# A change to a kernel

A Trainium2 kernel in Tile for eight cores. Each change is traced through the code before it is run; then its result is given, and at the end why.

## The inputs

From the reference program:

~~~python
kernel_name = 'mk_decoder_preln_d1_seqx_r4_ea51df'
~~~

The reference program's inputs, by name, type and shape, before any split over the cores:

~~~text
x: bfloat16 [4, 1024, 256]
ctx_1024: bfloat16 [4, 64, 256]
L0_attn_W_qkv: bfloat16 [256, 768]
L0_attn_b_qkv: bfloat16 [768]
L0_attn_W_out: bfloat16 [256, 256]
L0_attn_b_out: bfloat16 [256]
L0_xattn_Wq: bfloat16 [256, 256]
L0_xattn_bq: bfloat16 [256]
L0_xattn_Wk: bfloat16 [256, 256]
L0_xattn_bk: bfloat16 [256]
L0_xattn_Wv: bfloat16 [256, 256]
L0_xattn_bv: bfloat16 [256]
L0_xattn_Wo: bfloat16 [256, 256]
L0_xattn_bo: bfloat16 [256]
L0_ffn_W_fc: bfloat16 [1024, 256]
L0_ffn_ln_w: bfloat16 [1024]
L0_ffn_ln_b: bfloat16 [1024]
L0_ffn_W_proj: bfloat16 [256, 1024]
~~~

## The kernel

This version passes the check below. Lines that stand in the diff are not repeated here, as marked.

~~~python
import numpy as np
import concourse.bass as bass
from concourse import mybir
F32 = mybir.dt.float32
BF16 = mybir.dt.bfloat16
ACTF = mybir.ActivationFunctionType
ALU = mybir.AluOpType
AXX = mybir.AxisListType.X
P = 128
E = 256
H = 16
# ... lines 12 to 21 stand in the diff
    base = arm.logical - arm.logical % 8
    src = logical_to_physical_core_id(base + src_rank, arm.node_id_4)
    dst = logical_to_physical_core_id(base + dst_rank, arm.node_id_4)
    pa = PhysicalAddress.from_phys(dst, node_id=arm.node_id_4)
    return pa.pnc, pa.rid, get_dma_mask_from_physical(src, dst)
def kernel(tc, ins, outs):
    from contextlib import ExitStack
    with ExitStack() as st:
        build(tc, ins, outs[0], st)
def build(tc, ins, out, st):
    nc = tc.nc
    V, A, T, G = nc.vector, nc.scalar, nc.tensor, nc.gpsimd
    cpool = st.enter_context(tc.tile_pool(name="const", bufs=1))
    wpool = st.enter_context(tc.tile_pool(name="work", bufs=2))
    ppool = st.enter_context(tc.tile_pool(name="probs", bufs=8))
    psS = st.enter_context(tc.tile_pool(name="psS", bufs=2, space=bass.MemoryType.PSUM))
    psO = st.enter_context(tc.tile_pool(name="psO", bufs=1, space=bass.MemoryType.PSUM))
    psX = st.enter_context(tc.tile_pool(name="psX", bufs=1, space=bass.MemoryType.PSUM))
    psM = st.enter_context(tc.tile_pool(name="psM", bufs=2, space=bass.MemoryType.PSUM))
    def misc(shape, dt=F32):
        return psM.tile(shape, dt, name="misc")
    def bigp(shape):
        return psS.tile(shape, F32, name="S")
# ... lines 45 to 75 stand in the diff
    V.memset(mhalf[:], -0.5)
    ones_row = const([1, P], BF16, "ones_row")
    V.memset(ones_row[:], 1.0)
    ones_b = const([P, P], BF16, "ones_b")
# ... lines 80 to 91 stand in the diff
        ve = wpool.tile([P, n], F32, name="ln_ve")
        V.tensor_scalar(ve[:], var, LN_EPS, None, ALU.add)
# ... lines 94 to 183 stand in the diff
        tp = misc([P, 2, E], BF16)
        for o in range(2):
            for k in range(2):
                T.transpose(tp[:, k, o * P:(o + 1) * P], src[:, o, k * P:(k + 1) * P], ident)
        V.tensor_copy(dst[:], tp[:])
        return dst
    def prep_x():
        lr = const([P, 2, P], BF16, "lr")
        sc = const([P, 2], F32, "bsc")
        V.tensor_scalar(sc[:], cols[:, 0:2], 1.0 / 16.0, None, ALU.mult)
        for k in range(2):
            V.tensor_scalar(lr[:, k, :], ones_b[:], sc[:, k:k + 1], None, ALU.mult)
        yield
        bp = misc([P, E])
        for k in range(2):
            T.matmul(bp[:], lhsT=lr[:, k, :], rhs=wout[:, k, :], start=(k == 0), stop=False)
        T.matmul(bp[:], lhsT=ones_row[:], rhs=rows[:, 1, :], start=False, stop=True)
        b1 = const([P, E], F32, "b1")
        V.tensor_copy(b1[:], bp[:])
        W["b1"] = b1
        yield
        ctxT = const([P, 2, 2, 64], BF16, "ctxT")
        ctp = misc([P, 2, 64], BF16)
        for k in range(2):
            T.transpose(ctp[:, k, :], ctxt[:, k * P:(k + 1) * P], cst[0:64, 0:64])
        V.tensor_copy(ctxT[:], ctp[:].unsqueeze(2).to_broadcast([P, 2, 2, 64]))
        yield
        wkT = transpose_w(wk2, "wkT")
        yield
        K2m = const([P, 2, 8, 64], BF16, "K2m")
        k2 = misc([P, 2, 64])
        for c in range(2):
            for k in range(2):
                T.matmul(k2[:, c, :], lhsT=wkT[:, k, c * P:(c + 1) * P], rhs=ctxT[:, k, 0, :],
                         start=(k == 0), stop=(k == 1))
        k2s = const([P, 2, 64], BF16, "k2s")
        V.tensor_copy(k2s[:], k2[:])
        for c in range(2):
            V.tensor_tensor(K2m[:, c], k2s[:, c, :].unsqueeze(1).to_broadcast([P, 8, 64]),
                            cst[:, 128:136].unsqueeze(2).to_broadcast([P, 8, 64]), ALU.mult)
        yield
        W["A"] = const([P, 2, 2, 512], BF16, "A2")
        for c in range(2):
            for k in range(2):
                ap = misc([P, 512])
                T.matmul(ap[:], lhsT=wq2[:, c, k * P:(k + 1) * P], rhs=K2m[:, c].rearrange("p h m -> p (h m)"),
                         start=True, stop=True)
                V.tensor_copy(W["A"][:, k, c, :], ap[:])
                yield
        cb = misc([P, 8])
        for pr in range(8):
            c, g = pr // 4, pr % 4
            T.matmul(cb[:, pr:pr + 1], lhsT=K2m[:, c, 2 * g:2 * g + 2, :], rhs=cols[:, 4 + c:5 + c],
                     start=True, stop=True)
        ecb = const([P, 8], F32, "ecb")
        A.activation(ecb[:], cb[:], ACTF.Exp, scale=0.25)
        yield
        wvT = transpose_w(wv2, "wvT")
        yield
        v2 = misc([P, E])
        for k in range(2):
            T.matmul(v2[:], lhsT=ctxT[:, k, :, :], rhs=wvT[:, k, :], start=(k == 0), stop=(k == 1))
        v2v = v2[:].rearrange("p (pr two d) -> p pr two d", two=2, d=16)
        for i in range(2):
            hs = slice(64 * i, 64 * i + 64)
            V.tensor_tensor(V2x[hs, :, i, 0:16], v2v[hs, :, i, :],
                            ecb[hs].unsqueeze(2).to_broadcast([64, 8, 16]), ALU.mult)
            V.tensor_copy(V2x[hs, :, i, 16:17], ecb[hs].unsqueeze(2))
        yield
        W["woT"] = transpose_w(wo2, "woT")
        yield
        bp = misc([1, E])
        for k in range(2):
            T.matmul(bp[:], lhsT=cols[:, 2 + k:3 + k], rhs=W["woT"][:, k, :], start=(k == 0), stop=False)
        T.matmul(bp[:], lhsT=ones_row[0:1, 0:1], rhs=rows[:, 2, :], start=False, stop=True)
        W["b2"] = const([1, E], BF16, "b2")
        V.tensor_copy(W["b2"][:], bp[:])
# ... lines 261 to 368 stand in the diff
        V.reciprocal(r[:], Ov[:, :, 16])
        ao = wpool.tile([P, E], BF16, name="ao")
        V.tensor_tensor(ao[:].rearrange("p (h d) -> p h d", d=16), Ov[:, :, 0:16],
                        r[:].unsqueeze(2).to_broadcast([P, H, D]), ALU.mult)
        return ao
    def evac(dst, src, tail):
        if tail:
            A.activation(dst, src, ACTF.Copy)
        else:
            V.tensor_copy(dst, src)
    def transpose_act(src, name, tail):
        tp = misc([P, 2, P], BF16)
        for k in range(2):
            T.transpose(tp[:, k, :], src[:, k * P:(k + 1) * P], ident)
        dst = wpool.tile([P, 2, P], BF16, name=name)
        evac(dst[:], tp[:], tail)
        return dst
    def ln_stats(src):
        bs = wpool.tile([P, 6], F32, name="c_bs")
        mv = wpool.tile([P, 2], F32, name="c_mv")
        V.bn_stats(bs[:], src)
        V.bn_aggr(mv[:], bs[:])
        return mv, rstd_pool(mv[:, 1:2], 1)
    def ln_norm(src, mv, rs):
        xn = wpool.tile([P, E], BF16, name="c_xn")
        V.tensor_scalar(xn[:], src, mv[:, 0:1], rs[:], ALU.subtract, ALU.mult)
        return xn
    xn3T = [const([P, 2, P], BF16, f"xn3T{b}") for b in range(4)]
    x2c = [const([P, E], F32, f"x2c{b}") for b in range(4)]
    yout = [const([P, E], BF16, f"yout{b}") for b in range(4)]
    def chain(b, O):
        tail = b == 3
        ao = normalise(O)
        while "xb" not in W:
            yield
        X = psX.tile([P, E], F32, name="X")
        T.matmul(X[:], lhsT=ident, rhs=xb[:, b, :], start=True, stop=False, skip_group_check=True)
        yield
        aoT = transpose_act(ao, "aoT", tail)
        yield
        for k in range(2):
            T.matmul(X[:], lhsT=aoT[:, k, :], rhs=wout[:, k, :], start=False, stop=(k == 1), skip_group_check=True)
        mv, rs = ln_stats(X[:])
        yield
        xn = ln_norm(X[:], mv, rs)
        while "A" not in W:
            yield
        yield
        xn2T = transpose_act(xn, "xn2T", tail)
        yield
        while "b2" not in W:
            yield
        W["x", b] = (xn2T, X)
        while ("O2", b) not in W:
            yield
        yield
        O2 = W["O2", b]
        ao2 = normalise(O2)
        yield
        ao2T = transpose_act(ao2, "ao2T", False)
        yield
        for k in range(2):
            T.matmul(X[:], lhsT=ao2T[:, k, :], rhs=W["woT"][:, k, :], start=False, stop=(k == 1),
# ... lines 432 to 442 stand in the diff
            T.transpose(tp[:, k, :], xn3[:, k * P:(k + 1) * P], ident)
# ... lines 444 to 449 stand in the diff
        S = bigp([P, 8, P])
        for pr in range(8):
            c, g = pr // 4, pr % 4
            for k in range(2):
                T.matmul(S[:, pr, :], lhsT=W["A"][:, k, c, g * P:(g + 1) * P], rhs=xn2T[:, k, :],
                         start=(k == 0), stop=(k == 1))
        T.matmul(X[:], lhsT=ones_row[:], rhs=W["b2"][:], start=False, stop=False, skip_group_check=True)
        Stile["x", b] = S
    def x_exp(b):
        pt = wpool.tile([P, 8, P], BF16, name="pt2")
        A.activation(pt[:], Stile.pop(("x", b))[:], ACTF.Exp, scale=0.25)
        return pt
    def x_PV(b, pt):
        O2 = misc([P, 512])
        for pr in range(8):
            T.matmul(O2[:, pr * 34:(pr + 1) * 34], lhsT=pt[:, pr, :], rhs=V2x[:, pr, :, :],
                     start=(pr == 0), stop=True, skip_group_check=True)
        W["O2", b] = O2
    def ffn(b):
        Gt = wpool.tile([P, 8, P], BF16, name="G")
        G2 = wpool.tile([P, 8, P], BF16, name="G2")
        S = bigp([P, 8, P])
        for hf in range(2):
# ... lines 473 to 479 stand in the diff
        yield
        for hf in range(2):
            hs = slice(hf * 4, hf * 4 + 4)
# ... lines 483 to 489 stand in the diff
                     skip_group_check=True)
        yield
        sm = wpool.tile([P, 3], F32, name="sm")
        V.tensor_scalar(sm[:], y[:, 256:259], 1.0 / HID, None, ALU.mult)
        var = wpool.tile([P, 1], F32, name="var")
        V.scalar_tensor_tensor(var[:], sm[:, 0:1], sm[:, 1:2], sm[:, 2:3], ALU.mult, ALU.add)
# ... lines 496 to 501 stand in the diff
    every = [const([P, 8, E], BF16, f"every{b}") for b in range(4)]
    ov = out[:, :, :].flatten_outer_dims().rearrange("(r p t) d -> p r t d", r=8, t=4)
    def send(cc, blocks, sem):
        for arm in tc.SwitchCoreId([mybir.EngineType.Pool, mybir.EngineType.SP], n=128):
            r = arm.logical % 8
            pid, rid, mask = peer(arm, r, 0)
            for b in blocks:
                cc.remote_dma(every[b][:, r, :], yout[b][:], remote_sem=cc.sems[sem],
                              pid=pid, routing_id=rid, dma_engine_mask=mask)
            if r == 0:
                n = len(blocks) * sum(bin(peer(arm, s, 0)[2]).count("1") for s in range(8))
# ... lines 513 to 526 stand in the diff
        pt = ppool.tile([P, 8, P], BF16, name="pt")
# ... lines 528 to 540 stand in the diff
            next(g)
            return True
        except StopIteration:
            return False
    class Lane:
        def __init__(self):
            self.q = []
        def add(self, g):
            self.q.append(g)
        def pump(self, n):
            while self.q and n > 0:
                if step(self.q[0]):
                    n -= 1
                else:
                    self.q.pop(0)
        def run(self):
            while self.q:
                self.pump(1)
    def qmasks(u):
        for c in range(2):
# ... lines 561 to 618 stand in the diff
                if i >= 16 and i % 16 == 9:
                    stream.append(("x", i // 16 - 1))
            stream.append(("x", 3))
            def j_S(job):
                if job[0] == "t":
                    emit_S(job[1])
                else:
                    while job not in W:
                        la.pump(1)
                    x_S(job[1])
            fs = [ffn(b) for b in range(3)]
            for n, job in enumerate(stream):
                i = job[1]
                is_t = job[0] == "t"
                pt = emit_exp(i) if is_t else x_exp(i)
                if job == ("t", 63):
                    emit_PV(i, pt)
                    la.run()
                    c3 = chain(3, Ob[3])
# ... lines 638 to 643 stand in the diff
                if n + 2 < len(stream) and stream[n + 2] != ("x", 3):
                    j_S(stream[n + 2])
                if is_t:
                    emit_PV(i, pt)
                else:
                    x_PV(i, pt)
                if not is_t:
                    continue
                b = i // 16
# ... lines 653 to 662 stand in the diff
            step(c3)
            step(fs[0])
            step(c3)
            step(fs[0])
            step(fs[2])
            step(c3)
            step(fs[1])
            while step(c3):
                pass
            f3 = ffn(3)
            step(f3)
# ... lines 674 to 680 stand in the diff
~~~

## The check

Each version is built for the chip and then run in the instruction-level simulator with its race detector on. The run must end, and the outputs must be finite and agree with the reference within bounds. A version can fail by a data race, a semaphore race, a deadlock, NaN or inf, wrong values, a read of memory that it has not written, or a refusal by the build. The simulator fills memory that was never written with NaN and refuses most reads of bytes that still belong to an earlier tile. Tile gives a tile its slot at its first write; tiles of one tag take their slots in the order in which the code first writes them, while other ready work may be reordered; a deadlock over slots is found when the kernel is built.

## Change 1, to the kernel above

~~~diff
--- before.py
+++ after.py
@@ -12,10 +12,15 @@
 D = 16
 HID = 1024
 LN_EPS = 1e-5
+ALL8 = ("core_a", "core_b", "hbm")
 def input_shard_spec():
     return {
-        "x": (("core_a", "core_b"), None, None),
+        "x": (("core_a", "core_b"), "hbm", None),
         "ctx_1024": (("core_a", "core_b"), None, None),
+        "L0_ffn_W_fc": (ALL8, None),
+        "L0_ffn_W_proj": (None, ALL8),
+        "L0_ffn_ln_w": (ALL8,),
+        "L0_ffn_ln_b": (ALL8,),
     }
 def peer(arm, src_rank, dst_rank):
     from concourse.libnrt import PhysicalAddress, get_dma_mask_from_physical, logical_to_physical_core_id
@@ -45,31 +50,28 @@
     def const(shape, dt, name):
         return cpool.tile(shape, dt, name=name)
     A.preload_act_table_set("natural_log_exp_and_others")
-    x = ins["x"][0]
-    xv = x.rearrange("(s p t) d -> p s t d", s=2, t=4)
-    xu = [const([P, 2, E], BF16, f"xu{u}") for u in range(4)]
-    hm = np.zeros((P, 128 + 8 + 4), np.float32)
+    xv = ins["x"][0].rearrange("(p t) d -> p t d", t=4)
+    xt = [const([P, n, E], BF16, f"xt{i}") for i, n in enumerate((1, 1, 2))]
+    xs = [xt[0][:, 0, :], xt[1][:, 0, :], xt[2][:, 0, :], xt[2][:, 1, :]]
+    hm = np.zeros((P, 136), np.float32)
     hm[:, :128] = np.eye(P)
     for p in range(P):
         hm[p, 128 + p // 16] = 1.0
-        hm[p, 136 + (p % 64) // 16] = 1.0
     import ml_dtypes
     cst_d = nc.inline_tensor(hm.astype(ml_dtypes.bfloat16), name="cst_d")
-    cst = const([P, 140], BF16, "cst")
+    cst = const([P, 136], BF16, "cst")
     ident = cst[:, 0:128]
     wq = ins["L0_attn_W_qkv"][:, :].rearrange("(k p) n -> p k n", p=P)
     wqkv = [const([P, 2, E], BF16, f"wqkv{i}") for i in range(3)]
-    nc.sync.dma_start(out=xu[0][:], in_=xv[:, :, 0, :])
+    rows = const([1, 3, E], BF16, "rows")
+    nc.sync.dma_start(out=xt[0][:], in_=xv[:, 0:1, :])
     A.dma_start(out=wqkv[0][:], in_=wq[:, :, 0:256])
     nc.sync.dma_start(out=cst[:], in_=cst_d[:, :])
+    A.dma_start(out=rows[:, 0, :], in_=ins["L0_attn_b_qkv"][0:256].unsqueeze(0))
+    nc.sync.dma_start(out=xt[1][:], in_=xv[:, 1:2, :])
     A.dma_start(out=wqkv[1][:], in_=wq[:, :, 256:512])
-    rows = const([1, 3, E], BF16, "rows")
-    A.dma_start(out=rows[:, 0, :], in_=ins["L0_attn_b_qkv"][0:256].unsqueeze(0))
+    nc.sync.dma_start(out=xt[2][:], in_=xv[:, 2:4, :])
     nc.sync.dma_start(out=wqkv[2][:], in_=wq[:, :, 512:768])
-    for u in range(1, 4):
-        nc.sync.dma_start(out=xu[u][:], in_=xv[:, :, u, :])
-    half_pe = T.partition_id() % 2
-    half_sp = nc.sync.partition_id() % 2
     epsc = const([P, 1], F32, "epsc")
     V.memset(epsc[:], LN_EPS)
     mhalf = const([P, 2], F32, "mhalf")
@@ -80,12 +82,15 @@
     V.memset(ones_b[:], 1.0)
     ones_f = const([P, P], F32, "ones_f")
     V.memset(ones_f[:], 1.0)
-    Vx = [const([P, 2, H, 17], BF16, f"Vx{u}") for u in range(4)]
-    for u in range(4):
-        V.memset(Vx[u][:, :, :, 16:17], 16.0)
+    KV = [const([P, 2, 528], BF16, f"KV{g}") for g in range(4)]
+    for g in range(2):
+        V.memset(KV[g][:, :, 256:528].rearrange("p s (h e) -> p s h e", e=17)[:, :, :, 16:17], 16.0)
+    def Kap(t, c):
+        return KV[t // 2][:, t % 2, c * P:(c + 1) * P]
+    def Vap(t):
+        return KV[t // 2][:, t % 2, 256:528].rearrange("p (h e) -> p h e", e=17)
     mask8 = const([P, 8, P], BF16, "mask8")
-    KT = [const([P, 2, E], BF16, f"KT{u}") for u in range(4)]
-    xnT = [const([P, 2, 2, P], BF16, f"xnT{u}") for u in range(4)]
+    xnT = [const([P, 2, P], BF16, f"xnT{u}") for u in range(4)]
     Qm = [const([P, 2, 8, P], BF16, f"Qm{u}") for u in range(4)]
     QT = [const([P, 2, P], BF16, f"QT{u}") for u in range(4)]
     def rstd_pool(var, n):
@@ -94,90 +99,73 @@
         rs = wpool.tile([P, n], F32, name="ln_rs")
         G.tensor_tensor(rs[:], ve[:], mhalf[:, :n], ALU.pow)
         return rs
-    def unit_stats(u):
-        mv = wpool.tile([P, 2, 2], F32, name="u_mv")
-        for s in range(2):
-            bs = wpool.tile([P, 6], F32, name="u_bs")
-            V.bn_stats(bs[:], xu[u][:, s, :])
-            V.bn_aggr(mv[:, s, :], bs[:])
-        return mv
-    def unit_norm(u, mv, rs):
-        xn = wpool.tile([P, 2, E], BF16, name="u_xn")
-        for s in range(2):
-            V.tensor_scalar(xn[:, s, :], xu[u][:, s, :], mv[:, s, 0:1], rs[:, s:s + 1], ALU.subtract, ALU.mult)
+    def stats(t, mv):
+        bs = wpool.tile([P, 6], F32, name="u_bs")
+        V.bn_stats(bs[:], xs[t])
+        V.bn_aggr(mv, bs[:])
+    def rstd_act(mv, n):
+        lg = wpool.tile([P, n], F32, name="u_lg")
+        A.activation(lg[:], mv, ACTF.Ln, bias=epsc[:])
+        rs = wpool.tile([P, n], F32, name="u_rs")
+        A.activation(rs[:], lg[:], ACTF.Exp, scale=-0.5)
+        return rs
+    def unit_norm(t, mean, rs):
+        xn = wpool.tile([P, E], BF16, name="u_xn")
+        V.tensor_scalar(xn[:], xs[t], mean, rs, ALU.subtract, ALU.mult)
         return xn
-    def unit_T(xn, k):
+    def unit_T(t, xn):
         tp = misc([P, 2, P], BF16)
-        for s in range(2):
-            T.transpose(tp[:, s, :], xn[:, s, k * P:(k + 1) * P], ident)
-        return tp
-    def unit_q(u, q):
+        for k in range(2):
+            T.transpose(tp[:, k, :], xn[:, k * P:(k + 1) * P], ident)
+        V.tensor_copy(xnT[t][:], tp[:])
+    def unit_q_bias(q):
+        for c in range(2):
+            T.matmul(q[:, c * P:(c + 1) * P], lhsT=rows[0:1, 0, c * P:(c + 1) * P], rhs=ones_row[:],
+                     start=(c == 0), stop=False, skip_group_check=True)
+    def unit_q(t, q):
         for c in range(2):
             for k in range(2):
-                T.matmul(q[:, c * P:(c + 1) * P], lhsT=wqkv[0][:, k, c * P:(c + 1) * P],
-                         rhs=xnT[u][:, k, bass.ds(half_pe, 1), :], start=(k == 0), stop=False)
-            T.matmul(q[:, c * P:(c + 1) * P], lhsT=rows[0:1, 0, c * P:(c + 1) * P], rhs=ones_row[:],
-                     start=False, stop=True)
-    def unit_k(u, kk, c):
-        for k in range(2):
-            T.matmul(kk[:, c * 256:(c + 1) * 256], lhsT=wqkv[1][:, k, c * P:(c + 1) * P],
-                     rhs=xnT[u][:, k].rearrange("p s q -> p (s q)"), start=(k == 0), stop=(k == 1))
-    def unit_v(u):
-        v = misc([P, 2, E])
-        for s in range(2):
+                T.matmul(q[:, c * P:(c + 1) * P], lhsT=wqkv[0][:, k, c * P:(c + 1) * P], rhs=xnT[t][:, k, :],
+                         start=False, stop=(k == 1), skip_group_check=True)
+    def unit_k(t, kk):
+        for c in range(2):
             for k in range(2):
-                T.matmul(v[:, s, :], lhsT=xnT[u][:, k, s, :], rhs=wqkv[2][:, k, :], start=(k == 0), stop=(k == 1))
-        V.tensor_copy(Vx[u][:, :, :, 0:16], v[:].rearrange("p s (h d) -> p s h d", d=16))
+                T.matmul(kk[:, c * P:(c + 1) * P], lhsT=wqkv[1][:, k, c * P:(c + 1) * P], rhs=xnT[t][:, k, :],
+                         start=(k == 0), stop=(k == 1))
+    def unit_v(t):
+        v = misc([P, E])
+        for k in range(2):
+            T.matmul(v[:], lhsT=xnT[t][:, k, :], rhs=wqkv[2][:, k, :], start=(k == 0), stop=(k == 1))
+        V.tensor_copy(Vap(t)[:, :, 0:16], v[:].rearrange("p (h d) -> p h d", d=16))
     def qmask(u, c, j):
         hs = slice(j * 4, j * 4 + 4)
         V.tensor_tensor(Qm[u][:, c, hs, :], QT[u][:, c, :].unsqueeze(1).to_broadcast([P, 4, P]),
                         mask8[:, hs, :], ALU.mult)
-    def unit(u, mv):
-        rs = rstd_pool(mv[:, :, 1], 2)
-        yield
-        xn = unit_norm(u, mv, rs)
-        yield
-        for k in range(2):
-            tp = unit_T(xn, k)
-            V.tensor_copy(xnT[u][:, k], tp[:])
-        yield
-        kk = misc([P, 512])
-        for c in range(2):
-            unit_k(u, kk, c)
-        V.tensor_copy(KT[u][:].rearrange("p c q -> p (c q)"), kk[:])
-        yield
-        unit_v(u)
-        yield
-        q = misc([P, 256])
-        unit_q(u, q[:])
-        V.tensor_copy(QT[u][:].rearrange("p c q -> p (c q)"), q[:])
-        yield
     def load_w(name):
         t = const([P, 2, E], BF16, "w_" + name)
         nc.sync.dma_start(out=t[:], in_=ins[name][:, :].rearrange("(k p) n -> p k n", p=P))
         return t
+    fcs = const([P, E], BF16, "fcs")
+    nc.sync.dma_start(out=fcs[:], in_=ins["L0_ffn_W_fc"][:, :])
+    pjs = const([P, 2, P], BF16, "pjs")
+    nc.sync.dma_start(out=pjs[:], in_=ins["L0_ffn_W_proj"][:, :].rearrange("(k p) h -> p k h", p=P))
+    wout = load_w("L0_attn_W_out")
     ctxt = const([64, E], BF16, "ctxt")
     nc.sync.dma_start(out=ctxt[:], in_=ins["ctx_1024"][0])
     wk2 = load_w("L0_xattn_Wk")
+    wq2 = load_w("L0_xattn_Wq")
     wv2 = load_w("L0_xattn_Wv")
-    wout = load_w("L0_attn_W_out")
-    xres = const([P, 4, E], BF16, "xres")
-    nc.sync.dma_start(out=xres[:], in_=xv[:, bass.ds(half_sp, 1), :, :])
-    wq2 = load_w("L0_xattn_Wq")
     wo2 = load_w("L0_xattn_Wo")
-    wfc = const([P, 8, E], BF16, "wfc")
-    nc.sync.dma_start(out=wfc[:], in_=ins["L0_ffn_W_fc"][:, :].rearrange("(p t) d -> p t d", t=8))
-    wpj = const([P, 2, HID], BF16, "wpj")
-    nc.sync.dma_start(out=wpj[:], in_=ins["L0_ffn_W_proj"][:, :].rearrange("(k p) n -> p k n", p=P))
     cols = const([P, 6], BF16, "cols")
+    lnwb = const([P, 2], BF16, "lnwb")
     G.dma_start(out=cols[:, 0:2], in_=ins["L0_attn_b_qkv"][512:768].rearrange("(c p) -> p c", p=P))
-    G.dma_start(out=cols[:, 2:4], in_=ins["L0_xattn_bv"][:].rearrange("(c p) -> p c", p=P))
-    G.dma_start(out=cols[:, 4:6], in_=ins["L0_xattn_bq"][:].rearrange("(c p) -> p c", p=P))
     G.dma_start(out=rows[:, 1, :], in_=ins["L0_attn_b_out"][:].unsqueeze(0))
-    G.dma_start(out=rows[:, 2, :], in_=ins["L0_xattn_bo"][:].unsqueeze(0))
-    lnwb = const([P, 2, 8], BF16, "lnwb")
-    G.dma_start(out=lnwb[:, 0, :], in_=ins["L0_ffn_ln_w"][:].rearrange("(p t) -> p t", t=8))
-    G.dma_start(out=lnwb[:, 1, :], in_=ins["L0_ffn_ln_b"][:].rearrange("(p t) -> p t", t=8))
+    G.dma_start(out=lnwb[:, 0:1], in_=ins["L0_ffn_ln_w"][:].unsqueeze(1))
+    G.dma_start(out=lnwb[:, 1:2], in_=ins["L0_ffn_ln_b"][:].unsqueeze(1))
+    def late_loads():
+        G.dma_start(out=cols[:, 2:4], in_=ins["L0_xattn_bv"][:].rearrange("(c p) -> p c", p=P))
+        G.dma_start(out=cols[:, 4:6], in_=ins["L0_xattn_bq"][:].rearrange("(c p) -> p c", p=P))
+        G.dma_start(out=rows[:, 2, :], in_=ins["L0_xattn_bo"][:].unsqueeze(0))
     W = {}
     def transpose_w(src, name):
         dst = const([P, 2, E], BF16, name)
@@ -261,108 +249,74 @@
         yield
     V2x = const([P, 8, 2, 17], BF16, "V2x")
     xb = const([P, 4, E], BF16, "xb")
-    lnwf = const([P, 8], F32, "lnwf")
-    asum = const([P, 2, 4], F32, "asum")
-    tern = [const([P, 2048], BF16, f"tern{i}") for i in range(2)]
-    flat = [w[:].rearrange("p a b -> p (a b)") for w in (wfc, wpj)]
-    wpT0 = const([P, 8, E], BF16, "wpT0")
-    wpT = const([P, 8, 258], BF16, "wpT")
+    asum = const([P, 2], F32, "asum")
+    gall = const([P, 8, 2], F32, "gall")
+    wsh = const([P, 770], BF16, "wsh")
+    wts = const([P, 8, 770], BF16, "wts")
+    lnwf = const([P, 2], F32, "lnwf")
     def prep_pool():
         G.memset(V2x[:], 0.0)
-        G.memset(wpT[:, :, 256:257], 1.0)
-        G.memset(wpT[:, :, 257:258], -1.0)
-        G.tensor_copy(lnwf[:], lnwb[:, 0, :])
+        G.memset(wsh[:, 512:513], 1.0)
+        G.memset(wsh[:, 513:514], -1.0)
+        G.tensor_copy(lnwf[:], lnwb[:])
         yield
         while "b1" not in W:
             yield
         for t in range(4):
-            G.tensor_tensor(xb[:, t, :], xres[:, t, :], W["b1"][:], ALU.add)
+            G.tensor_tensor(xb[:, t, :], xs[t], W["b1"][:], ALU.add)
             yield
         W["xb"] = 1
-        while "thr" not in W:
-            yield
-        thr = W["thr"]
-        for wi in range(2):
-            for j in range(4):
-                js = slice(j * 512, (j + 1) * 512)
-                ta = wpool.tile([P, 512], BF16, name="ta")
-                tb = wpool.tile([P, 512], BF16, name="tb")
-                G.tensor_scalar(ta[:], flat[wi][:, js], thr[:, wi, 1:2], 1.0, ALU.is_ge, ALU.subtract)
-                G.tensor_scalar(tb[:], flat[wi][:, js], thr[:, wi, 0:1], None, ALU.is_gt)
-                G.tensor_tensor(tern[wi][:, js], tb[:], ta[:], ALU.add)
-                W["tern", wi, j] = 1
-                yield
-        while "wpT0" not in W:
-            yield
-        for t in range(8):
-            G.tensor_scalar(wpT[:, t, 0:256], wpT0[:, t, :], lnwf[:, t:t + 1], None, ALU.mult)
-            yield
-        W["wpT"] = 1
-    def prep_f():
-        for wi in range(2):
-            for j in range(4):
-                V.tensor_reduce(asum[:, wi, j:j + 1], flat[wi][:, j * 512:(j + 1) * 512], AXX, ALU.add,
-                                apply_absolute_value=True)
-                yield
-        asum2 = const([P, 2], F32, "asum2")
-        V.tensor_reduce(asum2[:], asum[:], AXX, ALU.add)
+    def prep_f(cc):
+        V.tensor_reduce(asum[:, 0:1], fcs[:], AXX, ALU.add, apply_absolute_value=True)
+        V.tensor_reduce(asum[:, 1:2], pjs[:].rearrange("p a b -> p (a b)"), AXX, ALU.add, apply_absolute_value=True)
+        cc.remote_dma_broadcast_einops(gall[:].rearrange("p r w -> p r w"), asum[:], remote_sem=cc.sems[2],
+                                       repeat="R p f -> S p R f")
+        cc.wait_inc(cc.sems[2], 16, acquire=[gall[:]])
+        for _ in range(14):
+            yield
+        gsum = const([P, 2], F32, "gsum")
+        V.tensor_reduce(gsum[:], gall[:].rearrange("p r w -> p w r"), AXX, ALU.add)
         yield
         gm = misc([P, 2])
-        T.matmul(gm[:], lhsT=ones_f[:], rhs=asum2[:], start=True, stop=True)
+        T.matmul(gm[:], lhsT=ones_f[:], rhs=gsum[:], start=True, stop=True)
         thr = const([P, 2, 2], F32, "thr")
         V.tensor_scalar(thr[:, :, 0], gm[:], 1.0 / (HID * E), 1e-6, ALU.mult, ALU.add)
         V.tensor_scalar(thr[:, :, 1], thr[:, :, 0], -0.5, None, ALU.mult)
         V.tensor_scalar(thr[:, :, 0], thr[:, :, 0], 0.5, None, ALU.mult)
-        W["thr"] = thr
-        yield
-        W["wfT"] = const([P, 2, 8, P], BF16, "wfT")
-        for tt in range(2):
-            while ("tern", 0, 2 * tt + 1) not in W:
-                yield
-            yield
+        yield
+        tern = []
+        for wi, w in enumerate((fcs[:], pjs[:].rearrange("p a b -> p (a b)"))):
+            ta = const([P, E], BF16, f"ta{wi}")
+            tb = const([P, E], BF16, f"tb{wi}")
+            V.tensor_scalar(ta[:], w, thr[:, wi, 1:2], 1.0, ALU.is_ge, ALU.subtract)
+            V.tensor_scalar(tb[:], w, thr[:, wi, 0:1], None, ALU.is_gt)
+            V.tensor_tensor(tb[:], tb[:], ta[:], ALU.add)
+            tern.append(tb)
+            yield
+        yield
+        tp = misc([P, 2, 2, P], BF16)
+        for wi in range(2):
             for k in range(2):
-                tp = misc([P, 4, P], BF16)
-                for t in range(4):
-                    o = (tt * 4 + t) * 256 + k * P
-                    T.transpose(tp[:, t, :], tern[0][:, o:o + P], ident)
-                V.tensor_copy(W["wfT"][:, k, tt * 4:tt * 4 + 4], tp[:])
-                yield
-        tpjv = tern[1][:].rearrange("p (k hp t) -> p k hp t", k=2, t=8)
-        for k in range(2):
-            while ("tern", 1, 2 * k + 1) not in W:
-                yield
-            yield
-            for tt in range(2):
-                tp = misc([P, 4, P], BF16)
-                for t in range(4):
-                    T.transpose(tp[:, t, :], tpjv[:, k, :, tt * 4 + t], ident)
-                V.tensor_copy(wpT0[:, tt * 4:tt * 4 + 4, k * P:(k + 1) * P], tp[:])
-                yield
-        W["wpT0"] = 1
-        c0 = misc([1, E])
-        for t in range(8):
-            T.matmul(c0[:], lhsT=lnwb[:, 1, t:t + 1], rhs=wpT0[:, t, :], start=(t == 0), stop=(t == 7))
-            if t == 3:
-                yield
-        c0row = const([1, E], BF16, "c0row")
-        V.tensor_copy(c0row[:], c0[:])
-        yield
-        c0r = misc([P, E])
-        T.matmul(c0r[:], lhsT=ones_row[:], rhs=c0row[:], start=True, stop=True)
-        c0f = const([P, E], F32, "c0f")
-        V.tensor_copy(c0f[:], c0r[:])
-        W["c0"] = c0f
-        yield
-        while "wpT" not in W:
-            yield
-        cs = misc([P, E])
-        for t in range(8):
-            T.matmul(cs[:], lhsT=ones_b[:], rhs=wpT[:, t, 0:256], start=(t == 0), stop=(t == 7))
-            if t == 3:
-                yield
-        W["cs"] = const([P, E], F32, "csf")
-        V.tensor_copy(W["cs"][:], cs[:])
-        yield
+                T.transpose(tp[:, wi, k, :], tern[wi][:, k * P:(k + 1) * P], ident)
+        V.tensor_copy(wsh[:, 0:256], tp[:, 0])
+        wp0 = const([P, E], BF16, "wp0")
+        V.tensor_copy(wp0[:], tp[:, 1])
+        yield
+        G.tensor_scalar(wsh[:, 256:512], wp0[:], lnwf[:, 0:1], None, ALU.mult)
+        G.tensor_scalar(wsh[:, 514:770], wp0[:], lnwf[:, 1:2], None, ALU.mult)
+        cc.remote_dma_broadcast_einops(wts[:], wsh[:], remote_sem=cc.sems[3], repeat="R p f -> S p R f")
+        cc.wait_inc(cc.sems[3], 16, acquire=[wts[:]])
+        for _ in range(24):
+            yield
+        for nm, o in (("cs", 256), ("c0", 514)):
+            cs = misc([P, E])
+            for t in range(8):
+                T.matmul(cs[:], lhsT=ones_b[:], rhs=wts[:, t, o:o + 256], start=(t == 0), stop=(t == 7))
+                if t % 2 == 1:
+                    yield
+            W[nm] = const([P, E], F32, nm + "f")
+            V.tensor_copy(W[nm][:], cs[:])
+            yield
     def normalise(O):
         Ov = O[:, 0:272].rearrange("p (h e) -> p h e", e=17)
         r = wpool.tile([P, H], F32, name="rl")
@@ -432,11 +386,9 @@
                      skip_group_check=True)
         mv, rs = ln_stats(X[:])
         yield
-        while "c0" not in W:
-            yield
         xn3 = ln_norm(X[:], mv, rs)
         if not tail:
-            V.tensor_tensor(x2c[b][:], X[:], W["c0"][:], ALU.add)
+            V.tensor_copy(x2c[b][:], X[:])
         yield
         tp = misc([P, 2, P], BF16)
         for k in range(2):
@@ -444,6 +396,8 @@
         V.tensor_copy(xn3T[b][:], tp[:])
         if tail:
             V.tensor_tensor(x2c[b][:], X[:], W["c0"][:], ALU.add)
+        else:
+            W["x2", b] = 1
         yield
     def x_S(b):
         xn2T, X = W["x", b]
@@ -473,7 +427,7 @@
             for i in range(4):
                 t = hf * 4 + i
                 for k in range(2):
-                    T.matmul(S[:, t, :], lhsT=W["wfT"][:, k, t, :], rhs=xn3T[b][:, k, :],
+                    T.matmul(S[:, t, :], lhsT=wts[:, t, k * P:(k + 1) * P], rhs=xn3T[b][:, k, :],
                              start=(k == 0), stop=(k == 1))
             hs = slice(hf * 4, hf * 4 + 4)
             A.activation(Gt[:, hs, :], S[:, hs, :], ACTF.Gelu)
@@ -483,7 +437,7 @@
             V.tensor_tensor(G2[:, hs, :], Gt[:, hs, :], Gt[:, hs, :], ALU.mult)
         y = misc([P, 259])
         for t in range(8):
-            T.matmul(y[:, 0:258], lhsT=Gt[:, t, :], rhs=wpT[:, t, :], start=(t == 0), stop=(t == 7),
+            T.matmul(y[:, 0:258], lhsT=Gt[:, t, :], rhs=wts[:, t, 256:514], start=(t == 0), stop=(t == 7),
                      skip_group_check=True)
         for t in range(8):
             T.matmul(y[:, 258:259], lhsT=G2[:, t, :], rhs=ones_b[:, 0:1], start=False, stop=(t == 7),
@@ -496,6 +450,8 @@
         rs = rstd_pool(var[:], 1)
         tt = wpool.tile([P, E], F32, name="tt")
         V.scalar_tensor_tensor(tt[:], W["cs"][:], sm[:, 1:2], y[:, 0:256], ALU.mult, ALU.add)
+        if b < 3:
+            G.tensor_tensor(x2c[b][:], x2c[b][:], W["c0"][:], ALU.add)
         yield
         V.scalar_tensor_tensor(yout[b][:], tt[:], rs[:], x2c[b][:], ALU.mult, ALU.add)
         yield
@@ -513,14 +469,14 @@
                 cc.wait_inc(cc.sems[sem], n, acquire=[every[b][:] for b in blocks])
                 for b in blocks:
                     nc.sync.dma_start(out=ov[:, :, b, :], in_=every[b][:])
-    tiles = [(b, u, s, c) for b in range(4) for u in range(4) for s in range(2) for c in range(2)]
+    tiles = [(b, kb, c) for b in range(4) for kb in range(8) for c in range(2)]
     Stile = {}
     Ob = {}
     def emit_S(i):
-        b, u, s, c = tiles[i]
+        b, kb, c = tiles[i]
         S = bigp([P, 2, 512])
         for g in range(2):
-            T.matmul(S[:, g, :], lhsT=KT[u][:, c, s * P:(s + 1) * P],
+            T.matmul(S[:, g, :], lhsT=Kap(kb, c),
                      rhs=Qm[b][:, c, 4 * g:4 * g + 4].rearrange("p h q -> p (h q)"), start=True, stop=True)
         Stile[i] = S
     def emit_exp(i):
@@ -528,13 +484,13 @@
         A.activation(pt[:].rearrange("p h q -> p (h q)"), Stile.pop(i)[:].rearrange("p g n -> p (g n)"), ACTF.Exp)
         return pt
     def emit_PV(i, pt):
-        b, u, s, c = tiles[i]
+        b, kb, c = tiles[i]
         if b not in Ob:
             Ob[b] = psO.tile([P, 512], F32, name="O")
         first, last = i % 16 == 0, i % 16 >= 14
         for j in range(8):
             h = c * 8 + j
-            T.matmul(Ob[b][:, h * 17:h * 17 + 17], lhsT=pt[:, j, :], rhs=Vx[u][:, s, h, :],
+            T.matmul(Ob[b][:, h * 17:h * 17 + 17], lhsT=pt[:, j, :], rhs=Vap(kb)[:, h, :],
                      start=(first and j == 0), stop=last, skip_group_check=True)
     def step(g):
         try:
@@ -561,58 +517,88 @@
             for j in range(2):
                 qmask(u, c, j)
             yield
+    def qpart(t):
+        q = misc([P, E])
+        unit_q_bias(q)
+        unit_q(t, q)
+        V.tensor_copy(QT[t][:].rearrange("p c q -> p (c q)"), q[:])
+    def kpart(t):
+        kk = misc([P, E])
+        unit_k(t, kk)
+        V.tensor_copy(KV[t // 2][:, t % 2, 0:256], kk[:])
     def startup():
-        mv0 = unit_stats(0)
-        lg = wpool.tile([P, 2], F32, name="u_lg")
-        A.activation(lg[:], mv0[:, :, 1], ACTF.Ln, bias=epsc[:])
-        rs = wpool.tile([P, 2], F32, name="u_rs")
-        A.activation(rs[:], lg[:], ACTF.Exp, scale=-0.5)
+        mv = const([P, 4, 2], F32, "mv")
+        stats(0, mv[:, 0, :])
+        rs0 = rstd_act(mv[:, 0, 1:2], 1)
         V.tensor_copy(mask8[:, 0:4], cst[:, 128:132].unsqueeze(2).to_broadcast([P, 4, P]))
-        xn0 = unit_norm(0, mv0, rs)
+        xn0 = unit_norm(0, mv[:, 0, 0:1], rs0[:])
+        stats(1, mv[:, 1, :])
+        rs1 = rstd_act(mv[:, 1, 1:2], 1)
+        q = misc([P, E])
+        unit_q_bias(q)
+        unit_T(0, xn0)
         V.tensor_copy(mask8[:, 4:8], cst[:, 132:136].unsqueeze(2).to_broadcast([P, 4, P]))
-        for k in range(2):
-            tp = unit_T(xn0, k)
-            if k == 0:
-                A.activation(xnT[0][:, k], tp[:], ACTF.Copy)
-            else:
-                V.tensor_copy(xnT[0][:, k], tp[:])
-        mv1 = unit_stats(1)
-        sa = bigp([P, 2, 512])
-        q = misc([P, 256])
-        unit_q(0, q[:])
+        unit_q(0, q)
         A.activation(QT[0][:].rearrange("p c q -> p (c q)"), q[:], ACTF.Copy)
-        for c in range(2):
-            kk = sa[:, c, 0:512]
-            unit_k(0, kk, 0) if c == 0 else None
-            if c == 1:
-                for k in range(2):
-                    T.matmul(sa[:, 1, 0:256], lhsT=wqkv[1][:, k, P:2 * P],
-                             rhs=xnT[0][:, k].rearrange("p s q -> p (s q)"), start=(k == 0), stop=(k == 1))
-            A.activation(KT[0][:, c, :], sa[:, c, 0:256], ACTF.Copy)
-            for j in range(2):
-                qmask(0, c, j)
-        u1 = unit(1, mv1)
-        step(u1)
+        kk = misc([P, E])
+        unit_k(0, kk)
+        A.activation(KV[0][:, 0, 0:256], kk[:], ACTF.Copy)
+        qmask(0, 0, 0)
+        qmask(0, 0, 1)
+        xn1 = unit_norm(1, mv[:, 1, 0:1], rs1[:])
+        qmask(0, 1, 0)
+        qmask(0, 1, 1)
         emit_S(0)
-        step(u1)
+        unit_T(1, xn1)
         emit_S(1)
+        stats(2, mv[:, 2, :])
+        stats(3, mv[:, 3, :])
+        rs = rstd_pool(mv[:, 2:4, 1], 2)
+        kk = misc([P, E])
+        unit_k(1, kk)
+        V.tensor_copy(KV[0][:, 1, 0:256], kk[:])
         unit_v(0)
-        return u1
+        return mv, rs
+    def units(cc, mv, rs):
+        xn2 = unit_norm(2, mv[:, 2, 0:1], rs[:, 0:1])
+        unit_v(1)
+        xn3 = unit_norm(3, mv[:, 3, 0:1], rs[:, 1:2])
+        pair_send(cc, 0)
+        yield
+        unit_T(2, xn2)
+        kpart(2)
+        yield
+        unit_T(3, xn3)
+        yield
+        unit_v(2)
+        kpart(3)
+        yield
+        unit_v(3)
+        yield
+        pair_send(cc, 1)
+        late_loads()
+        for t in (1, 2, 3):
+            qpart(t)
+            yield
+    def pair_send(cc, g):
+        for arm in tc.SwitchCoreId([ENG.Pool], n=128):
+            r = arm.logical % 8
+            pid, rid, mask = peer(arm, r, r ^ 1)
+            cc.remote_dma(KV[2 + g][:].rearrange("p s n -> p (s n)"), KV[g][:].rearrange("p s n -> p (s n)"),
+                          remote_sem=cc.sems[g], pid=pid, routing_id=rid, dma_engine_mask=mask)
+            cc.wait_inc(cc.sems[g], bin(peer(arm, r ^ 1, r)[2]).count("1"), acquire=[KV[2 + g][:]])
     ENG = mybir.EngineType
-    with tc.collective(replica_groups=[list(range(8))], shared_outs=[e[:] for e in every], sems=2) as cc:
+    shared = [KV[2], KV[3], gall, wts] + every
+    with tc.collective(replica_groups=[list(range(8))], shared_outs=[e[:] for e in shared], sems=6) as cc:
         with tc.manual_schedule(engines={ENG.PE, ENG.Activation, ENG.DVE, ENG.Pool}):
             la, lb, lp = Lane(), Lane(), Lane()
-            la.add(startup())
-            lp.add(prep_pool())
-            lb.add(prep_x())
-            lb.add(prep_f())
-            def unit_late(u):
-                mv = unit_stats(u)
-                yield from unit(u, mv)
-            for u in (2, 3):
-                la.add(unit_late(u))
+            mv, rs = startup()
+            la.add(units(cc, mv, rs))
             for u in (1, 2, 3):
                 la.add(qmasks(u))
+            lp.add(prep_pool())
+            pf = prep_f(cc)
+            lb.add(prep_x())
             stream = []
             for i in range(64):
                 stream.append(("t", i))
@@ -638,6 +624,8 @@
                     la.add(c3)
                     lb.run()
                     lp.run()
+                    while step(pf):
+                        pass
                     j_S(("x", 3))
                     step(fs[0])
                     continue
@@ -653,10 +641,13 @@
                 if i % 16 == 15:
                     la.run()
                     la.add(chain(b, Ob[b]))
-                la.pump(2 if b == 0 else 1)
-                if i >= 2:
-                    lb.pump(2 if b == 1 else 1)
-                lp.pump(1)
+                la.pump(1)
+                if i >= 8:
+                    lb.pump(1)
+                if i >= 9:
+                    step(pf)
+                if i >= 6:
+                    lp.pump(1)
             step(c3)
             step(fs[1])
             step(fs[0])
@@ -674,7 +665,7 @@
             for f in fs:
                 while step(f):
                     pass
-            send(cc, [0, 1, 2], 0)
+            send(cc, [0, 1, 2], 4)
             while step(f3):
                 pass
-            send(cc, [3], 1)
+            send(cc, [3], 5)
~~~

### Trace

1. Hunks in order.
- Input specs: x is split over `hbm` too, the FFN weights and norms over `ALL8`.
- Loads: `xu` and `xres` become `xt`/`xs`; `cst` shrinks to 136 columns.
- `KT` and `Vx` become four `KV` tiles [P,2,528].
- Unit helpers now work on one 128-token tile; `unit_q_bias` is new.
- Weight loads: `fcs`, `pjs`, `late_loads`.
- New tiles `gall`, `wsh`, `wts`; `prep_f` is rewritten around two broadcasts on sems 2 and 3.
- `chain`: the wait for `c0` goes, and `x2c` becomes a copy. `ffn` reads `wts` and adds `c0` on Pool.
- The tile index becomes (b, kb, c); `startup`, `units`, `pair_send` on sems 0 and 1; the loop's pumps; `send` on sems 4 and 5, `sems=6`.

2. Does the new layout address the right rows? Before, a core read `xv[:, half, :, :]`, so its rows were half*512 + 4p + t. Now `ins["x"][0]` has 512 rows and "(p t) d" gives 4p + t. Output order "(r p t)" is kept, and r^1 is the other half if `hbm` is the low rank bit, which `partition_id() % 2` used before. Keys come in a different order, but the sum over keys does not depend on order. Query tile b uses `Qm[b]`, `xb[:, b]` and `yout[b]` from the same t.

3. Is all of `KV` written before it is read or sent? K goes to columns 0:256, V to the first 16 of every 17 columns in 256:528, and the ones column is `memset` for g in 0, 1. `KV[2]` and `KV[3]` arrive whole by `pair_send`, ones column included. `startup` writes K0, V0, K1. The first step of `units` does `unit_v(1)` and then `pair_send(cc, 0)`, so `KV[0]` is complete when sent.

4. Are reads traced after the writes? `la.pump(1)` at t0 reaches the yield after `pair_send(cc, 0)`; t1 does K2; t2 T3; t3 V2 and K3; t4 V3; t5 `pair_send(cc, 1)`, `late_loads` and `qpart(1)`; t6 and t7 the other Q parts. `emit_S(4)` (kb 2) is traced at t2 before that trip's pump, after K2. `emit_S(6)` at t4 follows K3. PV(4) at t4 follows V2 and PV(6) at t6 follows V3. `emit_S(8)` at t6 follows the wait on sem 0; `emit_S(12)` at t10 follows the wait on sem 1. `qmasks(1)` runs at t8 and t9, and `emit_S(16)` comes at t14. Order holds in every trip.

5. Can the pair exchange hang or race? Each core issues its send before its own wait on Pool, and no earlier Pool instruction reads what the peer sends. The destination tiles have no local writer, and each semaphore serves one transfer with its count taken from the peer's mask. `acquire=[KV[2 + g][:]]` orders the local readers behind the wait. Sources are not rewritten after the send.

6. Does `unit_q_bias` break accumulation? c=0 has start=True, which the Trainium skill's PSUM page says clears the written bits of the bank. c=1 with start=False finds clear bits and overwrites. The four `unit_q` matmuls then add. `unit_T(0, xn0)` in between writes another `misc` tile, hence another bank, so its clearing does not reach q. In `unit_k` c=1's start clears bits only after c=0 has ended; the data stays.

7. Slots in `startup`: q and tp take both `misc` slots; `kk` waits for tp's DVE copy or q's Activation copy, neither of which needs a later PE instruction. `u_xn` has two slots: xn0 is released by `unit_T(0)`, xn1 by `unit_T(1)`, before xn2 and xn3 are written. `u_rs` holds rs0 and rs1. No cycle appears.

8. `prep_x` runs one step per trip from t8: b1 at t9, K2m at t12, A at t13 to t16, V2x at t19, b2 at t21. `late_loads` came at t5, before `cols[:, 4 + c]` at t17. `prep_pool` memsets V2x and columns 512:514 of `wsh` at t6 and sets "xb" at t13, before `chain(0)` at t15. `chain(0)` passes its b2 wait at t22, and x_S(0) is traced at t24.

9. Do held `misc` tiles exceed two? `prep_f` steps once per t job from t9: 14 empty yields to t22, gsum t23, gm t24, ternaries t25 and t26, tp t28, broadcast t29, 24 yields to t52. The cs accumulator is held t53 to t57, c0 from t58 to t62. `O2` of block 2 is taken in job x2, after t57, when cs has been copied. At t58 `chain(2)` only yields and c0 takes the second slot; `normalise(O2)` at t59 frees the first; `transpose_act` at t60 takes it. Never three at once. During t53 to t57 `chain(2)` merely yields. `ffn` tiles begin only after `while step(pf)`, so c0 and cs are finished.

10. Values of the FFN. `gsum` sums over r, the fp32 ones matmul over partitions, and division by HID*E is the global mean. `fcs` holds hidden unit r*128+p; its transposes give `wsh[:, 0:256]` as [e in k, k*128+h], which matches `wts[:, t, k * P:(k + 1) * P]`. `pjs` transposes give [h, k*128+e], scaled by ln_w into 256:512 and ln_b into 514:770. Columns 512 and 513 are 1 and -1, so 256:514 has the 258 columns y needs. cs and c0 sum over t and partitions through `ones_b`; each product of a ternary with a bf16 weight is exact.

11. `x2c` for b < 3: DVE copies X, then Pool adds `c0` in `ffn`, then DVE reads it; Tile orders these. All Pool operands are SBUF. Removal of the `c0` wait in `chain` is safe for b = 3 as well, since `prep_f` is exhausted at t63 before `chain(3)` reaches its use.

12. Is every operand accepted? `V.tensor_copy(wsh[:, 0:256], tp[:, 0])` pairs [128,256] with [128,2,128], 256 elements each. Elsewhere copies flatten first, as in "p c q -> p (c q)". The Trainium skill does not say whether the builder insists on equal ranks; this stays an open risk. `wp0` has the same form.

13. Is 16 right for `remote_dma_broadcast_einops`? The count per sender is inside the builder and not printed; 8 senders at 2 each would give 16. Both broadcasts use separate semaphores and destinations with no other writer, and `gall` and `wts` stand in `shared_outs`.

14. Weighing: no ordering, slot, address or value fault follows from the printed lines. The riskiest new access is PE's read of `wts` and `KV[2]`, remote-written memory, closed by `cc.wait_inc(..., acquire=...)` traced earlier. What remains is the copy's rank mismatch (a refusal) and the broadcast count. The forecast is a pass.

Verdict before the run: it passes the check (chance of passing: 73 in 100).

### Result

The version passed the check.

## Why change 1 passed

A near version read memory that it had not written, or went out of bounds:

~~~text
concourse.bass_interp.WorkerFailure: Worker process crashed during simulation: 1 (exit code 1), 2 (exit code 1), 3 (exit code 1), 4 (exit code 1), 5 (exit code 1), 6 (exit code 1), 7 (exit code 1), 8 (exit code 1)
Worker 1 raised RuntimeError: Attempt to read data for sbuf tensor KV1_143 (id: 20) accessed memory that's partially uninitialized
(The other workers' errors are in this exception's `raised`, and on stderr.)
~~~

From that version to this one:

~~~diff
--- before.py
+++ after.py
@@ -571,7 +571,7 @@
         unit_T(3, xn3)
         yield
+        unit_v(2)
         kpart(3)
         yield
-        unit_v(2)
         unit_v(3)
         yield
~~~

The risk is a read of `KV` traced before its write. In each trip of the stream loop, `emit_PV(i, pt)` comes before `la.pump(1)`, and each pump advances `units` by one yield. Trip 0 runs `unit_v(1)` and `pair_send(cc, 0)`, trip 1 `kpart(2)`, trip 2 `unit_T(3, xn3)`, trip 3 `unit_v(2)` and `kpart(3)`, trip 4 `unit_v(3)`. `tiles[4]` has kb 2, so trip 4's `emit_PV` reads `Vap(2)` in `KV[1]`. The line that keeps it right is `unit_v(2)` in the fourth segment, one trip earlier.

The near version had `unit_v(2)` after the next yield, so its write was traced in trip 4's pump, behind the read. A dependency then only makes the write follow the read. `Vap(2)[:, h, :]` covers 17 columns: the `memset` had filled the last, and the 16 V columns were unwritten. That fits "KV1_143" and "partially uninitialized". The message names the tile but not the reading instruction. PV(4) follows by elimination: the K columns that S(4) to S(6) read were written in trips 1 and 3, `pair_send(cc, 1)` comes only in trip 5, and the two versions differ only in where `unit_v(2)` stands.

The deciding rule, that a read must be traced after its write, comes from the code's order and the message. For the remote halves, `acquire=` makes later reads wait.

On a chip. No chip run of this version is shown, and a pass in the simulator leaves that open.

The trace in hindsight. The forecast was right. Step 4 decided it: V2 in trip 3, "PV(4) at t4 follows V2", and the recount agrees. Step 5 is false in "before its own wait on Pool": `cc.wait_inc` by default executes nothing and holds no engine; this core's later accesses to the acquired buffers wait. Its conclusion stands. Step 13 guessed "8 senders at 2 each would give 16", which is the true count. The pass settles step 12's rank doubt about `V.tensor_copy(wsh[:, 0:256], tp[:, 0])`, and step 2's condition on the rank bit. Step 14 ranked the remote `KV[2]` and `wts` reads riskiest, while the near version broke on the local `KV[1]`.

To carry over. When producers in a stepped generator are moved across yields, list for each trip what is traced before the pump and what after, and check that each consumer's first trip comes later than its producer's pump.
